# Slot-based two-stage attention with gating, followed by a low-rank mixture feed-forward

A Trainium2 kernel in Tile, and a series of changes to it. Each change is traced through the code, then its result is given.

Each of four 512-token rows is split into NPAIR units, one per pair of 64-wide heads. Iteration n interleaves generators for project_keys of unit n+2 (p), project_values and attend_keys of n+1 (v, A), attend_values of n (B), combine of n-1 (w) and the feed-forward steps (m); x and y in a plan string are sum_keys and sum_values. PE sums split-precision products in the PSUM rings pj (2 slots), pa (4) and po (2), ACT and DVE evacuate them, and sync DMAs move weights, each split weight being kept in DRAM after its first load. Tiles of one tag share its slots in code order of first writes, and recorded reads and writes order everything else, so no slot deadlock arises if some order that respects both never needs more slots than a tag has. mixture(2) gets one m step per LAST iteration and finishes in the closing loop beside mixture(3) on the single `alphas` tile, which gives right values only for five or more units per row, so MIX serves at least two iterations for each of mixture(0) and mixture(1).

## The inputs

The reference program's inputs, by name, type and shape:

~~~text
L0_attn_hidden_states: float32 [4, 512, 512]
L0_attn_Wq: float32 [512, 1024]
L0_attn_Wk: float32 [512, 1024]
L0_attn_Wv: float32 [512, 2048]
L0_attn_Wg: float32 [512, 2048]
L0_attn_Ws: float32 [512, 1024]
L0_attn_Wo: float32 [2048, 512]
L0_attn_g_norm_weight: float32 [128]
L0_ffn_U: float32 [8, 512, 64]
L0_ffn_V: float32 [8, 64, 512]
L0_ffn_W1: float32 [512, 512]
L0_ffn_b1: float32 [512]
L0_ffn_W2: float32 [512, 8]
L0_ffn_b2: float32 [8]
~~~

## The kernel

This version passes the check below.

~~~python
from contextlib import ExitStack
import concourse.bass as bass
import concourse.tile as tile
from concourse import mybir
from concourse.masks import make_identity
from concourse._compat import with_exitstack
F32 = mybir.dt.float32
F32R = mybir.dt.float32r
AF = mybir.ActivationFunctionType
ALU = mybir.AluOpType
AX = mybir.AxisListType
PSUM = bass.MemoryType.PSUM
DRAM = bass.MemoryType.DRAM
@with_exitstack
def tile_abc_attention_ffn(
    ctx: ExitStack,
    tc: tile.TileContext,
    x: bass.AP,
    wq: bass.AP,
    wk: bass.AP,
    wv: bass.AP,
    wg: bass.AP,
    ws: bass.AP,
    wo: bass.AP,
    gnw: bass.AP,
    ffn_u: bass.AP,
    ffn_v: bass.AP,
    w1: bass.AP,
    b1: bass.AP,
    w2: bass.AP,
    b2: bass.AP,
    out: bass.AP,
):
    nc = tc.nc
    ACT, DVE, POOL, PE = nc.scalar, nc.vector, nc.gpsimd, nc.tensor
    NB, T, D = x.shape
    P = 128
    NKT = D // P
    NTB = T // P
    NPAIR = wq.shape[1] // P
    M = 64
    DV = gnw.shape[0]
    NE = w2.shape[1]
    EPS = 1e-5
    CLAMP = 32.0
    SCALE = M ** -0.5
    CH = 256
    NRAW = 6
    TMP = 7
    FIRST = "BvvymvmvAppxmppABmwwBmpAwmApw"
    MIX = "BvvymvmvAppxppABmwwBmpAwmApw"
    PLAIN = "BvvyvvAppxppABwwBpAwApw"
    LAST = "BvvyvmvAppxppABwwBpAwApw"
    def f(t):
        return t.bitcast(F32)
    cpool = ctx.enter_context(tc.tile_pool(name="const", bufs=1))
    wp = ctx.enter_context(tc.tile_pool(name="w", bufs=6))
    xp = ctx.enter_context(tc.tile_pool(name="x", bufs=2))
    wk1 = ctx.enter_context(tc.tile_pool(name="work1", bufs=1))
    wk2 = ctx.enter_context(tc.tile_pool(name="work2", bufs=2))
    wk3 = ctx.enter_context(tc.tile_pool(name="work3", bufs=3))
    sm = ctx.enter_context(tc.tile_pool(name="small", bufs=2))
    ps_pj = ctx.enter_context(tc.tile_pool(name="ps_pj", bufs=2, space=PSUM))
    ps_a = ctx.enter_context(tc.tile_pool(name="ps_a", bufs=4, space=PSUM))
    ps_o = ctx.enter_context(tc.tile_pool(name="ps_o", bufs=2, space=PSUM))
    dpool = ctx.enter_context(tc.tile_pool(name="scratch", bufs=1, space=DRAM))
    ACT.preload_act_table_set("natural_log_exp_and_others")
    with tc.high_priority(offset=5000):
        ident = cpool.tile([P, P], F32, name="ident")
        make_identity(nc, ident)
        meanw = cpool.tile([P, P], F32R, name="meanw")
        POOL.memset(meanw.bitcast(F32), 1.0 / DV)
        eps_t = cpool.tile([P, 1], F32, name="eps_t")
        POOL.memset(eps_t, EPS)
        one_t = cpool.tile([P, 1], F32, name="one_t")
        POOL.memset(one_t, 1.0)
        warm = ps_o.tile([P, P], F32, tag="po", name="warm")
        for _ in range(15):
            PE.matmul(warm, meanw, meanw, start=True, stop=True)
    gw_t = cpool.tile([P, 1], F32, name="gw_t")
    b1_t = cpool.tile([P, NKT], F32, name="b1_t")
    b2_t = cpool.tile([P, NE], F32, name="b2_t")
    w2_t = cpool.tile([P, NKT, NE], F32, name="w2_t")
    w2c = cpool.tile([P, NKT, 40], F32R, name="w2c")
    lgs = cpool.tile([P, T], F32, name="lgs")
    picks = cpool.tile([P, NKT * P], F32R, name="picks")
    alphas = cpool.tile([P, T], F32R, name="alphas")
    def prep_constants():
        nc.sync.dma_start(b1_t, b1.rearrange("(e p) -> p e", p=P))
        nc.sync.dma_start(b2_t, b2.partition_broadcast(P))
        nc.sync.dma_start(w2_t, w2.rearrange("(e p) k -> p e k", p=P))
        POOL.memset(w2c.bitcast(F32), 0.0)
        DVE.tensor_copy(w2c[:, :, 0:NE], w2_t)
        DVE.tensor_sub(w2c[:, :, 32 : 32 + NE], w2_t, w2c[:, :, 0:NE].bitcast(F32))
        POOL.memset(f(picks), 0.0)
        POOL.memset(f(alphas), 0.0)
        POOL.memset(lgs, 0.0)
        for r0 in (0, 32):
            v = picks[r0 : r0 + NE, :]
            POOL.memset(f(v), 1.0)
            v = v.rearrange("e (k r) -> e k r", r=M)
            POOL.affine_select(v, f(v), [[1, NE], [0, M]], ALU.is_equal, 0.0, base=0, channel_multiplier=-1)
    kept = {}
    def keep(key):
        kept[key] = dpool.tile([P, 2, 512], F32, name="kept_" + "_".join(map(str, key)))
        return kept[key]
    def load_block(key, src, a):
        wt = wp.tile([P, 2, 512], F32R, tag="wt", name="wt")
        if key in kept:
            with tc.high_priority(offset=50):
                nc.sync.dma_start(f(wt), kept[key])
        else:
            with tc.high_priority(offset=50):
                raw = wp.tile([P, 512], F32, tag="wraw", name="wraw", bufs=NRAW)
                nc.sync.dma_start(raw.rearrange("p (a b) -> p a b", a=a), src)
                if len(kept) < 7:
                    POOL.tensor_scalar(wt[:, 0, :], raw, 1.0, 0.0, ALU.mult, ALU.add)
                    POOL.tensor_sub(wt[:, 1, :], raw, f(wt[:, 0, :]))
                else:
                    ACT.copy(wt[:, 0, :], raw)
                    DVE.tensor_sub(wt[:, 1, :], raw, f(wt[:, 0, :]))
                nc.sync.dma_start(keep(key), f(wt))
        v = wt.rearrange("p s (a b) -> p s a b", a=a)
        return v[:, 0], v[:, 1]
    def mm3(out, terms, first=True, last=True):
        n = len(terms)
        for i, (l, r) in enumerate(terms):
            PE.matmul(out, l, r, start=first and i == 0, stop=last and i == n - 1)
    def proj_terms(wh, wl, xh, xl, sl=slice(None), swap=False):
        pr = [(wl, xh), (wh, xl), (wh, xh)]
        t = []
        for w, xx in pr:
            for kt in range(NKT):
                wkt = w(kt)
                xkt = xx[:, kt, sl]
                t.append((xkt, wkt) if swap else (wkt, xkt))
        return t
    def xt_tiles(nm):
        th = xp.tile([P, NKT, T], F32R, tag="xth", name=nm + "h")
        tl = xp.tile([P, NKT, T], F32R, tag="xtl", name=nm + "l")
        return th, tl
    def transpose_split(src, tb, th, tl):
        pt = ps_a.tile([P, NKT, P], F32, tag="pa", name="pt_x")
        ts = slice(tb * P, (tb + 1) * P)
        for kt in range(NKT):
            PE.transpose(pt[:, kt, :], src[:, tb, kt * P : (kt + 1) * P], ident)
        ACT.copy(th[:, :, ts], pt)
        DVE.tensor_sub(tl[:, :, ts], pt, f(th[:, :, ts]))
    def causal(at):
        v = at[:, 0:2].rearrange("p n s t -> p (n s) t")
        POOL.affine_select(v, f(v), [[0, 4], [1, P]], ALU.is_ge, 0.0, base=0, channel_multiplier=-1)
    def load_x(b):
        y = xp.tile([P, NTB, D], F32, tag="y", name=f"y_{b}")
        xv = x[b].rearrange("(tb p) d -> p tb d", p=P)
        xh, xl = xt_tiles(f"x_{b}")
        for tb in range(NTB):
            nc.sync.dma_start(y[:, tb, :], xv[:, tb, :])
        for tb in range(NTB):
            transpose_split(y, tb, xh, xl)
        return y, xh, xl
    def prep_ffn():
        prep_constants()
        yield
        vflat = ffn_v.rearrange("k r d -> (k r) d").rearrange("(a p) d -> p a d", p=P)
        for k in range(NKT):
            keep(("U", k))
        for n in range(2 * NKT):
            a = n % NKT
            raw = wp.tile([P, 512], F32, tag="wraw", name="wraw", bufs=NRAW)
            if n < NKT:
                nc.sync.dma_start(raw, vflat[:, a, :])
            else:
                nc.sync.dma_start(
                    raw.rearrange("p (k r) -> p k r", r=M),
                    ffn_u[:, a * P : (a + 1) * P, :].rearrange("k p r -> p k r"),
                )
            pt = ps_a.tile([P, 512], F32, tag="pa", name="pt_f")
            for kt in range(NKT):
                PE.transpose(pt[:, kt * P : (kt + 1) * P], raw[:, kt * P : (kt + 1) * P], ident)
            wt = wp.tile([P, 2, 512], F32R, tag="wt", name="wt_f")
            ACT.copy(wt[:, 0, :], pt)
            DVE.tensor_sub(wt[:, 1, :], pt, f(wt[:, 0, :]))
            if n < NKT:
                nc.sync.dma_start(keep(("V", a)), f(wt))
            else:
                for k in range(NKT):
                    nc.sync.dma_start(
                        kept[("U", k)][:, :, a * P : (a + 1) * P], f(wt)[:, :, k * P : (k + 1) * P]
                    )
            yield
    def project_keys(u, p, xh, xl):
        c0 = p * P
        def wide(w):
            return w[:, c0 : c0 + P].rearrange("(kt p) c -> p kt c", p=P)
        sh, sl = load_block(("s", p), wide(ws), NKT)
        ps = ps_pj.tile([P, 512], F32, tag="pj", name="ps_s")
        mm3(ps, proj_terms(lambda k: sh[:, k, :], lambda k: sl[:, k, :], xh, xl))
        et = wk2.tile([P, T], F32, tag="et", name="et", bufs=1)
        DVE.tensor_scalar(et, ps, CLAMP, -CLAMP, ALU.min, ALU.max)
        ACT.activation(et, et, AF.Exp)
        cum = wk1.tile([P, T], F32, tag="tmp", bufs=TMP, name="cum")
        DVE.tensor_tensor_scan(cum, et, et, 0.0, ALU.add, ALU.max)
        rc = wk2.tile([P, T], F32, tag="rc", name="rc")
        r0 = wk1.tile([P, T], F32, tag="tmp", bufs=TMP, name="r0")
        ACT.activation(r0, cum, AF.Ln)
        ACT.activation(r0, r0, AF.Exp, scale=-1.0)
        DVE.scalar_tensor_tensor(cum, cum, -1.0, r0, ALU.mult, ALU.mult)
        DVE.scalar_tensor_tensor(rc, cum, 2.0, r0, ALU.add, ALU.mult)
        u["rc"] = rc
        est = wk2.tile([P, 2, T], F32R, tag="est", name="est")
        POOL.tensor_scalar(est[:, 0, :], et, 1.0, 0.0, ALU.mult, ALU.add)
        POOL.tensor_sub(est[:, 1, :], et, f(est[:, 0, :]))
        u["est"] = est
        yield
        kh, kl = load_block(("k", p), wide(wk), NKT)
        ps = ps_pj.tile([P, 512], F32, tag="pj", name="ps_k")
        mm3(ps, proj_terms(lambda k: kh[:, k, :], lambda k: kl[:, k, :], xh, xl))
        kst = wk2.tile([P, 2, T], F32R, tag="kst", name="kst", bufs=1)
        ACT.copy(kst[:, 0, :], ps)
        DVE.tensor_sub(kst[:, 1, :], ps, f(kst[:, 0, :]))
        u["kst"] = kst
        kf = wk1.tile([P, CH], F32, tag="kf", name="kf")
        ACT.copy(kf, ps[:, 0:CH])
        yield
        pt = ps_a.tile([P, 512], F32, tag="pa", name="pt_e")
        for tb in range(NTB):
            PE.transpose(pt[:, tb * P : (tb + 1) * P], et[:, tb * P : (tb + 1) * P], ident)
        ee = wk2.tile([P, NTB, 2, P], F32R, tag="ee", name="ee")
        eh, el = ee[:, :, 0, :], ee[:, :, 1, :]
        ptv = pt.rearrange("p (tb c) -> p tb c", c=P)
        ACT.copy(eh, ptv)
        DVE.tensor_sub(el, ptv, f(eh))
        u["ee"], u["eh"], u["el"] = ee, eh, el
        yield
        qh, ql = load_block(("q", p), wide(wq), NKT)
        ps = ps_pj.tile([P, 512], F32, tag="pj", name="ps_q")
        mm3(ps, proj_terms(lambda k: qh[:, k, :], lambda k: ql[:, k, :], xh, xl))
        qst = wk2.tile([P, 2, T], F32R, tag="qst", name="qst", bufs=1)
        ACT.copy(qst[:, 0, :], ps)
        DVE.tensor_sub(qst[:, 1, :], ps, f(qst[:, 0, :]))
        u["qst"] = qst
        yield
        pt = ps_a.tile([P, 2, P], F32, tag="pa", name="pt_k")
        for tb in range(2):
            PE.transpose(pt[:, tb, :], kf[:, tb * P : (tb + 1) * P], ident)
        ktok = wk1.tile([P, 2, 2, P], F32R, tag="ktok", name="ktok")
        ACT.copy(ktok[:, :, 0, :], pt)
        DVE.tensor_sub(ktok[:, :, 1, :], pt, f(ktok[:, :, 0, :]))
        yield
        pt = ps_a.tile([P, 2, P], F32, tag="pa", name="pt_s1")
        for tb in range(2):
            PE.matmul(pt, ktok[:, tb, 0, :], ee[:, tb, :, :], start=tb == 0, stop=False)
        for tb in range(2):
            PE.matmul(pt[:, 0, :], ktok[:, tb, 1, :], eh[:, tb, :], start=False, stop=tb == 1)
        sf = wk1.tile([P, M], F32, tag="sf", name="sf")
        for h in range(2):
            hr = slice(64 * h, 64 * h + 64)
            ACT.copy(sf[hr, :], pt[hr, 1, hr])
            DVE.tensor_add(sf[hr, :], sf[hr, :], pt[hr, 0, hr])
        s1 = wk2.tile([P, 2, M], F32R, tag="s1", name="s1")
        ACT.copy(s1[:, 0, :], sf)
        POOL.tensor_sub(s1[:, 1, :], sf, f(s1[:, 0, :]))
        u["s1"] = s1
        yield
    def project_values(u, p, xh, xl):
        c0 = p * P
        gate = wk2.tile([P, 2, T], F32, tag="gate", name="gate")
        u["gate"] = gate
        def gates(h):
            g0 = 2 * c0 + h * DV
            gh, gl = load_block(("g", p, h), wg[:, g0 : g0 + DV].rearrange("(kt p) c -> p kt c", p=P), NKT)
            ps = ps_pj.tile([P, 512], F32, tag="pj", name="ps_g")
            mm3(ps, proj_terms(lambda k: gh[:, k, :], lambda k: gl[:, k, :], xh, xl))
            sg = wk1.tile([P, T], F32, tag="tmp", bufs=TMP, name="sg")
            ACT.activation(sg, ps, AF.Exp, scale=-1.0)
            ACT.activation(sg, sg, AF.Ln, bias=one_t)
            ACT.activation(sg, sg, AF.Exp, scale=-1.0)
            DVE.scalar_tensor_tensor(gate[:, h, :], ps, gw_t, sg, ALU.mult, ALU.mult)
        gates(0)
        yield
        vsrc = wv[:, 2 * c0 : 2 * c0 + 2 * P].rearrange("(kt p) c -> p kt c", p=P)
        va = load_block(("v", p, 0), vsrc[:, 0:2, :], 2)
        vb = load_block(("v", p, 1), vsrc[:, 2:4, :], 2)
        wvh = lambda k: (va, vb)[k // 2][0][:, k % 2, :]
        wvl = lambda k: (va, vb)[k // 2][1][:, k % 2, :]
        vh = wk2.tile([P, NTB, 2 * DV], F32R, tag="vh", name="vh")
        vl = wk2.tile([P, NTB, 2 * DV], F32R, tag="vl", name="vl")
        u["v"] = u["vh"], u["vl"] = vh, vl
        for t2 in range(2):
            ps = ps_pj.tile([P, 2, 2 * DV], F32, tag="pj", name="ps_v")
            for j in range(2):
                tb = 2 * t2 + j
                mm3(ps[:, j, :], proj_terms(wvh, wvl, xh, xl, slice(tb * P, (tb + 1) * P), True))
            ACT.copy(vh[:, 2 * t2 : 2 * t2 + 2, :], ps)
            DVE.tensor_sub(vl[:, 2 * t2 : 2 * t2 + 2, :], ps, f(vh[:, 2 * t2 : 2 * t2 + 2, :]))
            yield
        gates(1)
        yield
    def thrice(out, stat, mov):
        yield out, stat(1), mov(0)
        yield out, stat(0), mov(1)
        yield out, stat(0), mov(0)
    def issue(groups, close=True):
        groups = [list(g) for g in groups]
        for i in range(max(map(len, groups))):
            for g in groups:
                if i < len(g):
                    o, l, r = g[i]
                    PE.matmul(o, l, r, start=i == 0, stop=close and i == len(g) - 1)
    def rows_of(h):
        return slice(64 * h, 64 * h + 64)
    def attend(k, q, state, outs):
        pas = {}
        for c in (1, 0):
            o = c * CH
            groups = []
            for h in range(2):
                hr = rows_of(h)
                pa = pas[c, h] = ps_a.tile([P, 512], F32, tag="pa", name="pa")
                g = []
                for a, n in ((0, CH), (P, P)):
                    g += thrice(
                        pa[:, P - a : P - a + n],
                        lambda s: k[hr, s, o + a : o + a + P],
                        lambda s: q[hr, s, o + a : o + a + n],
                    )
                groups.append(g)
            issue(groups)
        groups = []
        for h in range(2):
            hr = rows_of(h)
            groups.append(list(thrice(outs[h][:, CH:T], lambda s: state[hr, s, :], lambda s: q[hr, s, CH:T])))
        issue(groups, close=False)
        ats = {}
        for c in (1, 0):
            for h in range(2):
                at = ats[c, h] = wk3.tile([P, 3, 2, P], F32R, tag="at", name="at", bufs=5)
                pb = pas[c, h][:, 0 : 3 * P].rearrange("p (n t) -> p n t", t=P)
                ACT.copy(at[:, :, 0, :], pb)
                DVE.tensor_sub(at[:, :, 1, :], pb, f(at[:, :, 0, :]))
                causal(at)
        return ats
    def accumulate(out, stat, ats, h):
        for c in (1, 0):
            o = c * CH
            at = ats[c, h]
            terms = []
            for a, n in ((0, CH), (P, P)):
                terms += thrice(
                    out[:, o + a : o + a + n],
                    lambda s: stat(2 * c + a // P, s),
                    lambda s: at[:, 1 - a // P : 1 - a // P + n // P, s, :],
                )
            for i, (o_, l, r) in enumerate(terms):
                PE.matmul(o_, l, r, start=c == 0 and i == 0, stop=i == len(terms) - 1)
    def sum_keys(u):
        ee, rc = u["ee"], u["rc"]
        okc = u["okc"] = wk1.tile([P, T], F32, tag="tmp", bufs=TMP, name="okc")
        for h in range(2):
            pk, hr = u["pk"][h], rows_of(h)
            accumulate(pk, lambda n, s: ee[:, n, s, hr], u["at"], h)
            DVE.tensor_mul(okc[hr, :], pk, rc[hr, :])
    def sum_values(u):
        v = u["v"]
        for h in range(2):
            pv, hv = u["pv"][h], slice(h * DV, (h + 1) * DV)
            accumulate(pv, lambda n, s: v[s][:, n, hv], u["at2"], h)
            sq = wk1.tile([P // 2, T], F32, tag="tmp", bufs=TMP, name="sq")
            sq2 = wk1.tile([P // 2, T], F32, tag="sql", name="sq2", bufs=2)
            ACT.activation(sq, pv[0:64, :], AF.Square)
            ACT.activation(sq2, pv[64:128, :], AF.Square)
            t1 = wk1.tile([P, T], F32, tag="tmp", bufs=TMP, name="t1")
            DVE.tensor_mul(t1, pv, u["gate"][:, h, :])
            sqs = wk1.tile([P, T], F32R, tag="sqs", name="sqs", bufs=2)
            DVE.tensor_add(sq, sq, sq2)
            POOL.tensor_scalar(sqs[0:64, :], sq, 1.0, 0.0, ALU.mult, ALU.add)
            DVE.tensor_sub(sqs[64:128, :], sq, f(sqs[0:64, :]))
            u.setdefault("sq", []).append((t1, sqs))
    def attend_keys(u):
        rc = u["rc"]
        u["pk"] = [ps_o.tile([P, 512], F32, tag="po", name="po_k")[0:64, :] for _ in range(2)]
        u["at"] = attend(u["kst"], u["qst"], u["s1"], u["pk"])
        yield
        okc = u["okc"]
        pt = ps_a.tile([P, 512], F32, tag="pa", name="pt_ok")
        for tb in range(NTB):
            PE.transpose(pt[:, tb * P : (tb + 1) * P], okc[:, tb * P : (tb + 1) * P], ident)
        ptv = pt.rearrange("p (n m) -> p n m", m=M)
        NG = 2 * NTB
        mx = sm.tile([P, NG], F32, tag="mx", name="mx")
        DVE.tensor_reduce(mx, ptv, AX.X, ALU.max)
        pr = wk1.tile([P, NG, M], F32, tag="tmp", bufs=TMP, name="pr")
        DVE.tensor_tensor(pr, ptv, mx.unsqueeze(2).to_broadcast([P, NG, M]), ALU.subtract)
        ACT.activation(pr, pr, AF.Exp, scale=SCALE)
        ssum = sm.tile([P, NG], F32, tag="ssum", name="ssum")
        DVE.tensor_reduce(ssum, pr, AX.X, ALU.add)
        rs = sm.tile([P, NG], F32, tag="rs", name="rs")
        DVE.reciprocal(rs, ssum)
        pn = pr
        POOL.tensor_mul(pn, pr, rs.unsqueeze(2).to_broadcast([P, NG, M]))
        yield
        eh, el = u["eh"], u["el"]
        vh, vl = u["vh"], u["vl"]
        pt = ps_a.tile([P, 512], F32, tag="pa", name="pt_s2")
        terms = []
        for ea, vb in ((el, vh), (eh, vl), (eh, vh)):
            for tb in range(2):
                terms.append((ea[:, tb, :], vb[:, tb, :]))
        mm3(pt[:, 0 : 2 * DV], terms)
        s2 = wk1.tile([P, 2, DV], F32R, tag="s2", name="s2")
        ACT.copy(s2[0:64, 0, :], pt[0:64, 0:DV])
        ACT.copy(s2[64:128, 0, :], pt[64:128, DV : 2 * DV])
        DVE.tensor_sub(s2[0:64, 1, :], pt[0:64, 0:DV], f(s2[0:64, 0, :]))
        DVE.tensor_sub(s2[64:128, 1, :], pt[64:128, DV : 2 * DV], f(s2[64:128, 0, :]))
        u["s2"] = s2
        yield
        pnf = pn.rearrange("p n m -> p (n m)")
        pt = ps_a.tile([P, 512], F32, tag="pa", name="pt_w")
        for tb in range(NTB):
            PE.transpose(pt[:, tb * P : (tb + 1) * P], pnf[:, tb * P : (tb + 1) * P], ident)
        w = wk1.tile([P, T], F32, tag="tmp", bufs=TMP, name="w")
        DVE.tensor_mul(w, pt, rc)
        wst = wk1.tile([P, 2, T], F32R, tag="wst", name="wst")
        ACT.copy(wst[:, 0, :], w)
        DVE.tensor_sub(wst[:, 1, :], w, f(wst[:, 0, :]))
        u["w"] = wst
        yield
    def attend_values(u):
        u["pv"] = [ps_o.tile([P, 512], F32, tag="po", name="po_v") for _ in range(2)]
        u["at2"] = attend(u["est"], u["w"], u["s2"], u["pv"])
        yield
        u["o"] = []
        for h in range(2):
            t1, sqs = u["sq"][h]
            pt = ps_a.tile([P, 512], F32, tag="pa", name="pt_ms")
            mm3(pt, [(meanw, sqs)])
            rstd = wk1.tile([P, T], F32, tag="tmp", bufs=TMP, name="rstd")
            ACT.activation(rstd, pt, AF.Ln, bias=eps_t)
            ACT.activation(rstd, rstd, AF.Exp, scale=-0.5)
            DVE.tensor_mul(t1, t1, rstd)
            oh = wk2.tile([P, T], F32R, tag="oh", name="oh")
            ol = wk2.tile([P, T], F32R, tag="ol", name="ol")
            ACT.copy(oh, t1)
            POOL.tensor_sub(ol, t1, f(oh))
            u["o"].append((oh, ol))
            yield
    def combine(u, p, y):
        wos = [
            load_block(
                ("o", p, h),
                wo[(2 * p + h) * DV : (2 * p + h + 1) * DV, :].rearrange("p (a d) -> p a d", a=1),
                1,
            )
            for h in range(2)
        ]
        for tb in range(NTB):
            po = ps_o.tile([P, 512], F32, tag="po", name="po_y")
            ts = slice(tb * P, (tb + 1) * P)
            terms = []
            for h in range(2):
                oh, ol = u["o"][h]
                woh, wol = wos[h][0][:, 0, :], wos[h][1][:, 0, :]
                terms += [(oh[:, ts], wol), (ol[:, ts], woh), (oh[:, ts], woh)]
            mm3(po, terms)
            DVE.tensor_add(y[:, tb, :], y[:, tb, :], po)
            yield
    def layernorm(y, tbs):
        n = len(tbs)
        mv = sm.tile([P, NTB, 2], F32, tag="mv", name="mv")
        for i, tb in enumerate(tbs):
            st = sm.tile([P, DVE.BN_STATS_DIM], F32, tag="bst", name="bst")
            DVE.bn_stats(st, y[:, tb, :])
            DVE.bn_aggr(mv[:, i, :], st)
        r = sm.tile([P, NTB], F32, tag="lr", name="lr")
        ACT.activation(r[:, 0:n], mv[:, 0:n, 1], AF.Ln, bias=eps_t)
        ACT.activation(r[:, 0:n], r[:, 0:n], AF.Exp, scale=-0.5)
        for i, tb in enumerate(tbs):
            DVE.tensor_scalar(y[:, tb, :], y[:, tb, :], mv[:, i, 0:1], r[:, i : i + 1], ALU.subtract, ALU.mult)
    def mixture(b, y):
        xh, xl = xt_tiles(f"x1_{b}")
        for tbs in ((0,), (1,), (2,), (3,)) if b == NB - 1 else ((0, 1), (2, 3)):
            layernorm(y, tbs)
            if tbs[-1] % 2 == 1:
                yield
        for tb in range(NTB):
            transpose_split(y, tb, xh, xl)
            if tb % 2 == 1:
                yield
        def hidden(e):
            wh, wl = load_block(("h", e), w1[:, e * P : (e + 1) * P].rearrange("(kt p) c -> p kt c", p=P), NKT)
            ps = ps_pj.tile([P, 512], F32, tag="pj", name="ps_h")
            mm3(ps, proj_terms(lambda k: wh[:, k, :], lambda k: wl[:, k, :], xh, xl))
            hf = wk1.tile([P, T], F32, tag="tmp", bufs=TMP, name="hf")
            ACT.activation(hf, ps, AF.Relu, bias=b1_t[:, e : e + 1])
            hh = wk1.tile([P, T], F32R, tag="sqh", name="hh", bufs=2)
            hl = wk1.tile([P, T], F32R, tag="sql", name="hl", bufs=2)
            ACT.activation(hh, ps, AF.Relu, bias=b1_t[:, e : e + 1])
            POOL.tensor_sub(hl, hf, f(hh))
            return hh, hl
        def logits(e, hh, hl):
            lg = ps_a.tile([P, 512], F32, tag="pa", name="pt_lg")
            mm3(lg[0:40, :], [(w2c[:, e, :], hh), (w2c[:, e, :], hl)])
            if e == 0:
                ACT.copy(lgs[0:40, :], lg[0:40, :])
            else:
                DVE.tensor_add(lgs[0:40, :], lgs[0:40, :], lg[0:40, :])
        def low_rank(kr):
            vth, vtl = load_block(("V", kr), None, NKT)
            if b == NB - 1 and kr >= 2:
                ps = ps_a.tile([P, 512], F32, tag="pa", name="ps_vx")
            else:
                ps = ps_pj.tile([P, 512], F32, tag="pj", name="ps_vx")
            mm3(ps, proj_terms(lambda k: vth[:, k, :], lambda k: vtl[:, k, :], xh, xl))
            return ps
        def weigh(kr, ps):
            pt = ps_a.tile([P, 512], F32, tag="pa", name="pt_ab")
            mm3(pt, [(picks[:, kr * P : (kr + 1) * P], alphas)])
            ab = wk1.tile([P, T], F32, tag="tmp", bufs=TMP, name="ab")
            ACT.copy(ab, pt)
            DVE.tensor_mul(ab, ab, ps)
            ah = wp.tile([P, T], F32R, tag="wraw", name="ah", bufs=NRAW)
            al_ = wp.tile([P, T], F32R, tag="wraw", name="al_", bufs=NRAW)
            ACT.copy(ah, ab)
            DVE.tensor_sub(al_, ab, f(ah))
            return ah, al_
        hs = None
        for e in range(NKT):
            nhs = hidden(e)
            if hs:
                logits(e - 1, *hs)
            hs = nhs
            yield
        ps = low_rank(0)
        logits(NKT - 1, *hs)
        pt = ps_a.tile([P, 512], F32, tag="pa", name="pt_al")
        for tb in range(NTB):
            PE.transpose(pt[:, tb * P : (tb + 1) * P], lgs[:, tb * P : (tb + 1) * P], ident)
        la = sm.tile([P, NTB, 40], F32, tag="la", name="la")
        DVE.tensor_copy(la, pt.rearrange("p (a c) -> p a c", c=P)[:, :, 0:40])
        al = sm.tile([P, NTB, NE], F32, tag="al", name="al")
        red = sm.tile([P, NTB], F32, tag="red", name="red")
        DVE.tensor_add(al, la[:, :, 0:NE], la[:, :, 32 : 32 + NE])
        DVE.tensor_add(al, al, b2_t.unsqueeze(1).to_broadcast([P, NTB, NE]))
        DVE.tensor_reduce(red, al, AX.X, ALU.max)
        DVE.tensor_sub(al, al, red.unsqueeze(2).to_broadcast([P, NTB, NE]))
        ACT.activation(al, al, AF.Exp)
        DVE.tensor_reduce(red, al, AX.X, ALU.add)
        DVE.reciprocal(red, red)
        DVE.tensor_mul(al, al, red.unsqueeze(2).to_broadcast([P, NTB, NE]))
        yield
        pss = {0: ps}
        if b == NB - 1:
            pss[1] = low_rank(1)
        pt = ps_a.tile([P, 512], F32, tag="pa", name="pt_alt")
        for tb in range(NTB):
            PE.transpose(pt[0:NE, tb * P : (tb + 1) * P], al[:, tb, :], ident)
        ACT.copy(alphas[0:NE, :], pt[0:NE, :])
        DVE.tensor_sub(alphas[32 : 32 + NE, :], pt[0:NE, :], f(alphas[0:NE, :]))
        if b == NB - 1:
            for kr in (2, 3):
                pss[kr] = low_rank(kr)
        avx = [weigh(0, ps)]
        yield
        avx.append(weigh(1, pss[1] if 1 in pss else low_rank(1)))
        yield
        for krs in ((0, 1), (2, 3)):
            ut = [load_block(("U", kr), None, 1) for kr in krs]
            for tb in range(NTB):
                ts = slice(tb * P, (tb + 1) * P)
                po = ps_o.tile([P, 512], F32, tag="po", name="po_f")
                terms = []
                for (ah, al_), (uh, ul) in zip(avx, ut):
                    terms += [(ah[:, ts], ul[:, 0, :]), (ah[:, ts], uh[:, 0, :]), (al_[:, ts], uh[:, 0, :])]
                mm3(po, terms)
                DVE.tensor_add(y[:, tb, :], y[:, tb, :], po)
                if krs[1] == NKT - 1 and (tb % 2 == 1 or b == NB - 1):
                    tbs = (tb,) if b == NB - 1 else (tb - 1, tb)
                    layernorm(y, tbs)
                    for t in tbs:
                        nc.sync.dma_start(out[b, t * P : (t + 1) * P, :], y[:, t, :])
                if tb % 2 == 1:
                    yield
            if krs[0] == 0:
                avx = []
                for kr in (2, 3):
                    avx.append(weigh(kr, pss[kr] if kr in pss else low_rank(kr)))
                    yield
    def steps(gen, n=1):
        for _ in range(n):
            if gen is not None and next(gen, True) is True:
                return
    def drain(gen):
        steps(gen, 1000)
    units = [(b, p) for b in range(NB) for p in range(NPAIR)]
    rows = {}
    us = {}
    def start(b):
        if b not in rows:
            rows[b] = load_x(b)
    def gen(fn, n):
        if not 0 <= n < len(units):
            return None
        b, p = units[n]
        start(b)
        u = us.setdefault(n, {})
        if fn in (project_keys, project_values):
            return fn(u, p, *rows[b][1:])
        if fn is combine:
            return fn(u, p, rows[b][0])
        return fn(u)
    with tc.high_priority(offset=4000):
        start(0)
    drain(gen(project_keys, 0))
    nc.sync.dma_start(gw_t, gnw.rearrange("(p o) -> p o", o=1))
    mixt = prep_ffn()
    for n in range(-1, len(units) + 1):
        if n + 2 < len(units) and n + 2 >= 0 and units[n + 2][1] == 0:
            drain(mixt)
        gens = {
            "A": gen(attend_keys, n + 1),
            "B": gen(attend_values, n),
            "p": gen(project_keys, n + 2),
            "v": gen(project_values, n + 1),
            "w": gen(combine, n - 1),
            "m": mixt,
        }
        ua, ub = us.get(n + 1), us.get(n) if n >= 0 else None
        if n >= len(units) - NPAIR:
            plan = LAST
        elif n < NPAIR - 1:
            plan = FIRST
        else:
            plan = MIX if n % NPAIR in range(1, NPAIR - 2) else PLAIN
        for c in plan:
            if c == "x":
                if ua:
                    sum_keys(ua)
            elif c == "y":
                if ub:
                    sum_values(ub)
            else:
                steps(gens[c])
        for c in "ABpvw":
            drain(gens[c])
        us.pop(n - 1, None)
        if n >= 1 and units[n - 1][1] == NPAIR - 1:
            b = units[n - 1][0]
            before, mixt = mixt, mixture(b, rows[b][0])
    alive = True
    while alive:
        alive = False
        for g in (before, mixt):
            if next(g, True) is None:
                alive = True
_INS = [
    "L0_attn_hidden_states",
    "L0_attn_Wq",
    "L0_attn_Wk",
    "L0_attn_Wv",
    "L0_attn_Wg",
    "L0_attn_Ws",
    "L0_attn_Wo",
    "L0_attn_g_norm_weight",
    "L0_ffn_U",
    "L0_ffn_V",
    "L0_ffn_W1",
    "L0_ffn_b1",
    "L0_ffn_W2",
    "L0_ffn_b2",
]
_OUTS = [((4, 512, 512), "float32")]
def kernel(**inputs):
    import numpy as _np
    import concourse.bacc as _bacc
    import concourse.tile as _tile
    from concourse import mybir as _mybir
    from concourse.bass_utils import run_bass_kernel_spmd as _run
    nc = _bacc.Bacc("TRN2", target_bir_lowering=False, num_devices=1)
    arrays, args = {}, []
    for name in _INS:
        a = _np.ascontiguousarray(inputs[name])
        arrays[f"in_{name}_dram"] = a
        args.append(nc.dram_tensor(f"in_{name}_dram", a.shape, _mybir.dt.from_np(a.dtype), kind="ExternalInput").ap())
    for i, (shape, dtype) in enumerate(_OUTS):
        dt = _mybir.dt.from_np(_np.dtype(dtype))
        args.append(nc.dram_tensor(f"out_{i}_dram", shape, dt, kind="ExternalOutput").ap())
    with _tile.TileContext(nc) as tc:
        tile_abc_attention_ffn(tc, *args)
    r = _run(nc, [arrays], core_ids=[0])
    got = tuple(r.results[0][f"out_{i}_dram"] for i in range(len(_OUTS)))
    return got[0]
~~~

## The check

Each version is built for the chip and then run in the instruction-level simulator with its race detector on. The run must end, and the outputs must be finite and agree with the reference within bounds. A version can fail by a data race (a PSUM bank conflict among them), a semaphore race, a deadlock, NaN or inf, wrong values, a read of memory that it has not written, or a refusal by the build. The simulator fills memory that was never written with NaN and refuses most reads of bytes that still belong to an earlier tile. Tile gives a tile its slot at its first write; tiles of one tag take their slots in the order in which the code first writes them, while other ready work may be reordered; a deadlock over slots is found when the kernel is built.

## Change 1, to the kernel above

~~~diff
--- before.py
+++ after.py
@@ -47,10 +47,10 @@
     CH = 256
     NRAW = 6
     TMP = 7
-    FIRST = "BvvymvmvAppxmppABmwwBmpAwmApw"
-    MIX = "BvvymvmvAppxppABmwwBmpAwmApw"
+    FIRST = "BvvyAvmvxpmpABmwwBmpmpAwmAmpwp"
+    MIX = "BvvyAvvxpmpABmwwBmppAmwAmpwp"
     PLAIN = "BvvyvvAppxppABwwBpAwApw"
-    LAST = "BvvyvmvAppxppABwwBpAwApw"
+    LAST = "BvvyAvvxppABmwwBppAwApwp"
     def f(t):
         return t.bitcast(F32)
     cpool = ctx.enter_context(tc.tile_pool(name="const", bufs=1))
~~~

The step strings FIRST, MIX and LAST are rewritten so that attend_keys opens right after sum_values and several project_keys and m steps move later, while PLAIN stays. Two things are to be checked: whether the seven tmp slots cover t1, okc, pr and every later tile in code order, and whether the po and at tiles of attend_values are released before those of attend_keys need them.

`sum_values` takes `sq` and `t1` per head. `sq` ends with the subtraction into `sqs`, but each `t1` stays until `ACT.copy(oh, t1)` and the `ol` subtraction. The two slots of oh and of ol are held by combine of unit n-1 through its fourth w step, so two tmp slots stay taken while the iteration runs on. To these two, v4 adds one `sg` that dies in its step, x adds `okc`, and the first p adds `cum` and `r0`: five. After A2 has transposed `okc`, `pr` remains until A4 beside one `rstd`, `hf`, `ab` or `w`: four. combine writes no tmp tile. The peak is five of seven.

The first B takes two po tiles and four at tiles. In y, `accumulate` issues 12 matmuls per head, reading two at tiles for each head and so all four, and `sq`, `sq2` and `t1` are the last readers of each pv. All stand before A and need nothing from it, so A finds zero live po and zero live at tiles. Between A and x, MIX and LAST have no m; FIRST's m there is prep_ffn, which writes no po tile.

Verdict: it passes the check.

Result: the version passed the check.

## Change 2, on top of change 1

~~~diff
--- before.py
+++ after.py
@@ -49,7 +49,7 @@
     TMP = 7
     FIRST = "BvvyAvmvxpmpABmwwBmpmpAwmAmpwp"
     MIX = "BvvyAvvxpmpABmwwBmppAmwAmpwp"
-    PLAIN = "BvvyvvAppxppABwwBpAwApw"
+    PLAIN = "BvvyAvvxppABwwBppAwApwp"
     LAST = "BvvyAvvxppABmwwBppAwApwp"
     def f(t):
         return t.bitcast(F32)
@@ -334,7 +334,7 @@
         ats = {}
         for c in (1, 0):
             for h in range(2):
-                at = ats[c, h] = wk3.tile([P, 3, 2, P], F32R, tag="at", name="at", bufs=5)
+                at = ats[c, h] = wk3.tile([P, 3, 2, P], F32R, tag="at", name="at", bufs=6)
                 pb = pas[c, h][:, 0 : 3 * P].rearrange("p (n t) -> p n t", t=P)
                 ACT.copy(at[:, :, 0, :], pb)
                 DVE.tensor_sub(at[:, :, 1, :], pb, f(at[:, :, 0, :]))
@@ -371,7 +371,7 @@
             ACT.activation(sq2, pv[64:128, :], AF.Square)
             t1 = wk1.tile([P, T], F32, tag="tmp", bufs=TMP, name="t1")
             DVE.tensor_mul(t1, pv, u["gate"][:, h, :])
-            sqs = wk1.tile([P, T], F32R, tag="sqs", name="sqs", bufs=2)
+            sqs = wk1.tile([P, T], F32R, tag="sqh", name="sqs", bufs=2)
             DVE.tensor_add(sq, sq, sq2)
             POOL.tensor_scalar(sqs[0:64, :], sq, 1.0, 0.0, ALU.mult, ALU.add)
             DVE.tensor_sub(sqs[64:128, :], sq, f(sqs[0:64, :]))
~~~

PLAIN takes the order with attend_keys right after sum_values, at goes from five to six slots, and sqs joins the two-slot tag sqh that hh uses. Two things are to be checked: whether every hh and sqs obtains an sqh slot without waiting on work ordered behind it, and whether the enlarged at ring, less the old sqs ring, fits in SBUF.

Each `sqs` lives from y to `mm3(pt, [(meanw, sqs)])` in the second or third B; each `hh` lives from one m step into the next, until its `logits`. The first MIX iteration's five m steps end at `hidden(0)`, so in the second one y finds one free sqh slot and the second `sqs` waits for `logits(0)`. That call sits in the m after the first p. It reads tiles already written and a pa slot behind A's four, none of which needs that `sqs`; with `sq` held, tmp peaks at six of seven (`sq`, two `t1`, `okc`, `cum`, `r0`).

`hidden(1)` then takes the slot that the second B frees, and `logits(1)` in the following m frees one for `hidden(2)`. In LAST the only m follows the second B, whose matmul has already freed a slot for the second `sqs`. PLAIN has no m. Every wait ends.

One at tile is 3*2*128*4 = 3,072 B, so six take 18,432 B. Dropping the sqs ring saves 2*2,048 B. The SBUF pools then total 210,016 B per partition, under the about 208 KiB that the Trainium skill's SBUF page calls usable.

Verdict: it passes the check.

Result: the version passed the check.

## Change 3, on top of change 2

~~~diff
--- before.py
+++ after.py
@@ -50,7 +50,7 @@
     FIRST = "BvvyAvmvxpmpABmwwBmpmpAwmAmpwp"
     MIX = "BvvyAvvxpmpABmwwBmppAmwAmpwp"
     PLAIN = "BvvyAvvxppABwwBppAwApwp"
-    LAST = "BvvyAvvxppABmwwBppAwApwp"
+    LAST = "BvvyvmvAppxppABwwBpAwApw"
     def f(t):
         return t.bitcast(F32)
     cpool = ctx.enter_context(tc.tile_pool(name="const", bufs=1))
@@ -334,7 +334,7 @@
         ats = {}
         for c in (1, 0):
             for h in range(2):
-                at = ats[c, h] = wk3.tile([P, 3, 2, P], F32R, tag="at", name="at", bufs=6)
+                at = ats[c, h] = wk3.tile([P, 3, 2, P], F32R, tag="at", name="at", bufs=5)
                 pb = pas[c, h][:, 0 : 3 * P].rearrange("p (n t) -> p n t", t=P)
                 ACT.copy(at[:, :, 0, :], pb)
                 DVE.tensor_sub(at[:, :, 1, :], pb, f(at[:, :, 0, :]))
~~~

LAST returns to its earlier order, with an m step between sum_values and attend_keys, and at returns to five slots, while sqs stays under tag sqh. Two things are to be checked: whether the m steps of LAST and the closing loop can always obtain sqh slots for hh beside live sqs tiles, and whether five at slots suffice where attend_keys directly follows sum_values.

LAST has one m per iteration, between y and A. When it runs `hidden(e)`, both sqh slots go to `sqs` tiles, so `hh` waits for the second B's `mm3(pt, [(meanw, sqs)])`. The `logits(e-1)` in the same m reads the `hh` of the iteration before, already written, so its `pt_lg` passes through pa and frees that slot for the second `sqs`. The waiting `ps_h` holds one of two pj slots; ps_g, ps_s, ps_k and ps_q pass through the other, and A, x and A2 reach the second B, which frees a slot for `hh`.

The closing loop has no `sqs`. mixture(2) has had NPAIR steps, at least five, and its last `logits` is step 9, while mixture(3) writes its first `hh` in step 5. In round five `before` is past step 9, so the generators do not meet on sqh.

Each attend writes four at tiles. The `accumulate` matmuls of y read all four of the previous attend before A in code order and need only pv and v, with no sqh slot. A finds zero live tiles, so four of five slots are used.

Verdict: it passes the check.

Result: the version passed the check.

## Change 4, on top of change 1

~~~diff
--- before.py
+++ after.py
@@ -48,8 +48,8 @@
     NRAW = 6
     TMP = 7
     FIRST = "BvvyAvmvxpmpABmwwBmpmpAwmAmpwp"
-    MIX = "BvvyAvvxpmpABmwwBmppAmwAmpwp"
-    PLAIN = "BvvyvvAppxppABwwBpAwApw"
+    MIX = "BvvymvmvAppxppABmwwBmpAwmApw"
+    PLAIN = "BvvyAvvxppABwwBppAwApwp"
     LAST = "BvvyAvvxppABmwwBppAwApwp"
     def f(t):
         return t.bitcast(F32)
~~~

MIX goes back to its earlier step order and PLAIN takes the order that opens attend_keys right after sum_values, with at left at five slots. Two things are to be checked: whether sum_values in PLAIN frees enough at and po slots for the attend_keys that follows, and whether combine can release the previous oh and ol without waiting on attend_values' new ones.

In PLAIN the first B writes two po tiles and four at tiles. y runs `accumulate` for each head, 12 matmuls that read two of the four at tiles, then `sq`, `sq2` and `t1`, the last readers of that pv. No m stands in PLAIN, so no `hl` competes for sql, and `sq2` ends at `DVE.tensor_add(sq, sq, sq2)`. When A follows, zero at and zero po tiles are live; it takes four of five and two of two. x, after two v steps, reads them all before the first w writes `po_y`.

oh and ol have two slots each, both held by unit n-1 until the fourth w, while the second B already wants the first new `oh`. That copy waits. combine needs two wt slots of six, the po slots that x freed, and y; none of these depends on the new `oh`. What waits keeps two `t1` in tmp, and `pr` with one `rstd` or `w` brings the count to four of seven. In MIX any m step between the w steps that writes `po_f` reads `avx` and `ut`, never `oh`. The fourth w therefore runs, and oh and ol are freed.

Verdict: it passes the check.

Result: the version passed the check.

## Change 5, on top of change 2

~~~diff
--- before.py
+++ after.py
@@ -48,7 +48,7 @@
     NRAW = 6
     TMP = 7
     FIRST = "BvvyAvmvxpmpABmwwBmpmpAwmAmpwp"
-    MIX = "BvvyAvvxpmpABmwwBmppAmwAmpwp"
+    MIX = "BvvymvmvAppxppABmwwBmpAwmApw"
     PLAIN = "BvvyAvvxppABwwBppAwApwp"
     LAST = "BvvyAvvxppABmwwBppAwApwp"
     def f(t):
~~~

MIX returns to the order with two m steps between sum_values and attend_keys, while sqs keeps sharing the two-slot tag sqh with hh. Two things are to be checked: whether hh can obtain an sqh slot in those m steps without its logits holding up the pa tile that releases sqs, and whether sq2 and hl obtain their sql slots in code order.

MIX holds five m steps and the first MIX iteration of a row ends at `hidden(0)`. The second opens "BvvymvmvA": its two early m steps run `hidden(1)` with `logits(0)`, then `hidden(2)` with `logits(1)`. Before them y writes two `sqs` tiles, the second once `logits(0)` has released the old `hh`. Both sqh slots are now `sqs`, and the `hh` of `hidden(1)` needs one of them.

An `sqs` is released by `mm3(pt, [(meanw, sqs)])` in the second or third B, into a pa tile `pt_ms`. pa tiles are first written in code order, and the `pt_lg` of `logits(1)` stands ahead of A's four and of `pt_ms`. Its matmuls read the `hh` of `hidden(1)`. So `hh` waits for `sqs`, `sqs` for `pt_ms`, `pt_ms` for `pt_lg`, and `pt_lg` for that same `hh`. Meanwhile the two `ps_h`, each unread by its `hh` activation, fill both pj slots and stop `ps_g`.

The sql ring adds no fault: each `sq2` ends at its `tensor_add`, and `hl` is written only after `hh`. The circle through sqh and pa cannot open.

Verdict: it deadlocks.

Result: the version deadlocked.

~~~text
DeadlockException: Deadlock detected!
Tile y_2_7920 (needed by I-7923, InstDMACopy from kernel.py::157) is waiting for a slot of tag 'y' of pool 'x' (bufs=2); all of that tag's slots are held by y_0_123, y_1_3737.
Tile hh_5926 (needed by I-5928, InstActivation from kernel.py::497) is waiting for a slot of tag 'sqh' of pool 'work1' (bufs=2); all of that tag's slots are held by sqs_5878, sqs_5900.
Tile ps_g_5993 (needed by I-5994, InstMatmult from kernel.py::128) is waiting for a slot of tag 'pj' of pool 'ps_pj' (bufs=2); all of that tag's slots are held by ps_h_5911, ps_h_5968.
Tile wt_6222 (needed by I-6223, InstDMACopy from kernel.py::111) is waiting for a slot of tag 'wt' (without tag= or offset=, a tile's tag is its name) of pool 'w' (bufs=6); all of that tag's slots are held by wt_5991, wt_6063, wt_6092, wt_6147, wt_6190, wt_6220.
[cut]
~~~

## Change 6, on top of change 4

~~~diff
--- before.py
+++ after.py
@@ -48,9 +48,9 @@
     NRAW = 6
     TMP = 7
     FIRST = "BvvyAvmvxpmpABmwwBmpmpAwmAmpwp"
-    MIX = "BvvymvmvAppxppABmwwBmpAwmApw"
+    MIX = "BvvyAvvxpmpABmwwBmppAmwAmpwp"
     PLAIN = "BvvyAvvxppABwwBppAwApwp"
-    LAST = "BvvyAvvxppABmwwBppAwApwp"
+    LAST = "BvvyvmvAppxppABwwBpAwApw"
     def f(t):
         return t.bitcast(F32)
     cpool = ctx.enter_context(tc.tile_pool(name="const", bufs=1))
~~~

MIX takes the order with attend_keys right after sum_values, LAST returns to its earlier order, and sqs keeps its own tag. Two things are to be checked: whether hl held between MIX's m steps leaves sq2 an sql slot in every sum_values, and whether LAST advances the mixture far enough that the closing loop's two generators fit the sqh and sql slots.

`hl` and `sq2` share the two sql slots. The first MIX iteration's fifth m is `hidden(0)`, so one `hl` is live when y of the second iteration runs. `sq2` of the first head takes the other slot and ends at `DVE.tensor_add(sq, sq, sq2)`; the second head's takes it again. The m after the first p then writes the next `hl` beside the old one, two of two, and `logits(0)` frees the old. `logits(3)` is step 9, the fourth m of that iteration, so no later y in the row meets an `hl`. In LAST one `hl` also spans two iterations, which leaves the same free slot.

LAST has one m, and mixture(2) is the current `mixt` for NPAIR of its iterations. `hh` and `hl` exist only in steps 5 to 9. In closing round r, `before` runs step NPAIR + r ahead of mixture(3)'s step r. With NPAIR at least five, `before` passes step 9 by round four, and mixture(3) writes its first `hh` and `hl` in round five. Each generator alone holds two at most, which the two-slot tags sqh and sql provide.

Verdict: it passes the check.

Result: the version passed the check.

## Change 7, to the kernel above

~~~diff
--- before.py
+++ after.py
@@ -334,7 +334,7 @@
         ats = {}
         for c in (1, 0):
             for h in range(2):
-                at = ats[c, h] = wk3.tile([P, 3, 2, P], F32R, tag="at", name="at", bufs=5)
+                at = ats[c, h] = wk3.tile([P, 3, 2, P], F32R, tag="at", name="at", bufs=6)
                 pb = pas[c, h][:, 0 : 3 * P].rearrange("p (n t) -> p n t", t=P)
                 ACT.copy(at[:, :, 0, :], pb)
                 DVE.tensor_sub(at[:, :, 1, :], pb, f(at[:, :, 0, :]))
~~~

The at tag in attend gets six slots in place of five, with the step strings and every other pool unchanged. Two things are to be checked: whether SBUF has room per partition for one more [P, 3, 2, P] tile beside all other pools, including the separate sqs ring, and whether each at slot is reused only after accumulate has read its previous tile.

One at tile takes 3*2*128*4 = 3,072 B per partition, so six take 18,432 B. The other pools, per partition: w has six `wt` of 4,096 B and six `wraw` of 2,048 B, 36,864 B. x has two each of y, xth and xtl at 8,192 B, 49,152 B. work1 has seven tmp, two each of sqs, sqh and sql, wst, ktok, kf, s2 and sf, 35,072 B. work2 comes to 64,512 B. In const, `ident`, `meanw`, `w2c`, `lgs`, `picks` and `alphas` alone take 7,808 B.

Together that is 211,840 B. The Trainium skill's SBUF page gives about 208 KiB usable on trn2, about 212,800 B, so at most about 1,000 B remain. The last SBUF pool opened is "small" with two buffers; its `la` tile of 4*40*4 = 640 B needs 1,280 B by itself, before `al`, `mv` and the rest.

Slot reuse is sound: sum_keys or sum_values reads all four at tiles before the next attend in code order, and a slot is given out again only after those reads. The space decides: "small" cannot be placed, and the build stops there.

Verdict: the build refuses it.

Result: the version was refused by the build.

~~~text
ValueError: Not enough space for pool "small" with 1.9375 kb per partition, max_allocated=0 in MemoryType.SB. There was 0.6875 kb per partition left
  Pool allocated at kernel.py:62
  line 688, in kernel: tile_abc_attention_ffn(tc, *args)
~~~
